# A change to a kernel

A Trainium2 kernel in raw Bass. Each change is traced through the code before it is run; then its result is given, and at the end why.

## The inputs

The reference program's inputs, by name, type and shape:

~~~text
x: float32 [16, 512, 256]
ctx_1024: float32 [16, 1601, 256]
mask_BxS2_bk0: bool [16, 1601]
L0_xattn_Wq: float32 [256, 256]
L0_xattn_Wkv: float32 [256, 512]
L0_xattn_Wp: float32 [256, 256]
L0_xattn_bp: float32 [256]
L0_xattn_ln_g: float32 [16]
L0_xattn_ln_b: float32 [16]
L0_ffn_U1: float32 [256, 64]
L0_ffn_V1: float32 [64, 1024]
L0_ffn_b1: float32 [1024]
L0_ffn_U2: float32 [1024, 64]
L0_ffn_V2: float32 [64, 256]
L0_ffn_b2: float32 [256]
L1_xattn_Wq: float32 [256, 16]
L1_xattn_bq: float32 [16]
L1_xattn_Wk: float32 [256, 16]
L1_xattn_bk: float32 [16]
L1_xattn_Wv: float32 [256, 16]
L1_xattn_bv: float32 [16]
L1_xattn_Wout: float32 [256, 256]
L1_xattn_bout: float32 [256]
L1_ffn_phi: float32 [256, 64, 32]
L1_ffn_W: float32 [64, 256, 256]
L1_ffn_b: float32 [64, 256]
~~~

## The kernel

This version passes the check below. Parts that the changes do not touch are left out, as marked.

~~~python
from contextlib import ExitStack
import concourse.bass as bass
from concourse import mybir
ALU = mybir.AluOpType
ACT = mybir.ActivationFunctionType
AX = mybir.AxisListType
F32 = mybir.dt.float32
BF16 = mybir.dt.bfloat16
I32 = mybir.dt.int32
P = 128
B, S, D = 16, 512, 256
NK = 1601
QT = S // P
KC = -(-NK // P)
KL = NK - (KC - 1) * P
H, HD = 16, 16
HG = 4
G = H // HG
NP = 6 * HD
NR = NP + 3
PW = -(-NK // 4)
RANK, FF = 64, 1024
FC = FF // P
A1 = 16
NS, SP_, NE = 2048, 32, 64
EPS = 1e-5
ROOT_SEED = 0x5F3759DF
NB = 5
HV = HD + 1
GV = HG * HV
STEPS = G * KC
GELU_C = 0.7978845608028654
GELU_A = 0.044715
def key_rows(c):
    return P if c < KC - 1 else KL
def chunks_of(n):
    return {0: range(0, 4), 2: range(4, 8), 3: range(8, 12), 4: range(12, 13)}[n]
def block_of(c):
    return (0, 2, 3, 4)[c // 4]
HEAD_BANK = (
    [("T", 0, 0), ("T", 0, 1)] + [("K", c) for c in range(4)] + [("kv1", 0), ("T", 1, 0), ("T", 1, 1), ("Q", 0), ("Q", 1)]
    + [("X", 0, 0), ("X", 0, 1), ("T", 2, 0), ("T", 2, 1)] + [("K", c) for c in range(4, 8)]
    + [("kv1", 1), ("X", 1, 0), ("X", 1, 1), ("T", 3, 0), ("T", 3, 1), ("K", 8), ("K", 9), ("X", 2, 0), ("K", 10),
       ("X", 2, 1), ("K", 11), ("kv1", 2), ("T", 4, 0), ("K", 12), ("kv1", 3), ("X", 3, 0), ("X", 3, 1), ("X", 4, 0)])
HEAD_PACE = 0.82
def woven():
    at = []
    def put(pos, of, *label):
        at.append((pos, len(at), of, label))
    head = {}
    for i, label in enumerate(HEAD_BANK):
        head[label] = i * HEAD_PACE
    head["X", 4, 0] += 2.0
    for label, pos in head.items():
        put(pos, 1, *label)
# ... lines 56 to 64 stand in the diff
    for label, pos in head.items():
        if label[0] == "X":
            put(pos + 1.0, 1, "stX", *label[1:])
    put(head["T", 0, 1] + 0.5, 1, "ld", 2)
    put(head["T", 1, 1] + 0.5, 1, "ld", 3)
    put(head["T", 2, 1] + 0.5, 1, "ld", 4)
    put(head["T", 3, 1] + 0.5, 2, "ld", 1)
    put(head["T", 4, 0] + 0.5, 2, "ld", 0)
    put(head["X", 4, 0] + 1.2, 1, "ldS", 0)
    put(head["X", 4, 0] + 2.2, 1, "ldS", 1)
    put(40.4, 1, "ldS", 2)
    put(40.7, 1, "ldV", 0)
    put(0.5, 0, "ldS", 3)
    put(0.6, 0, "ldV", 1)
    put(14.5, 0, "ldV", 2)
    put(27.5, 0, "ldV", 3)
    put(0.0, -1, "ldX")
    put(1.4, -1, "base", 1)
    put(4.0, -1, "attnT", 0)
    put(4.34, -1, "attnT", 1)
    put(5.34, -1, "proj", 0)
    put(5.67, -1, "proj", 1)
    put(6.34, -1, "res", 1, 0)
    put(6.67, -1, "res", 1, 1)
    for t in range(QT):
        put((6.67, 7.0, 7.34, 7.67)[t], -1, "bns", 1, t)
        put((25.34, 25.7, 26.0, 26.34)[t], -1, "bns", 2, t)
        put((44.0, 44.34, 45.0, 45.34)[t], -1, "bns", 3, t)
    put(8.0, -1, "lnv", 1)
    put(8.01, -1, "lna", 1)
    put(8.02, -1, "base", 2)
    put(9.67, -1, "xT", 1, 0)
    put(10.0, -1, "xT", 1, 1)
    put(10.34, -1, "u1")
    for f in range(FC):
        put((11.0, 11.34, 11.67, 12.0, 15.9, 16.67, 17.67, 18.67)[f], -1, "V1", f)
        put((11.34, 11.67, 12.67, 13.67, 16.34, 17.34, 18.34, 19.34)[f], -1, "gpre", f)
        put((12.34, 13.34, 14.0, 14.67, 18.0, 19.0, 20.0, 21.0)[f], -1, "gtanh", f)
        put((12.35, 13.35, 14.01, 14.68, 18.01, 19.01, 20.01, 21.01)[f], -1, "gpost", f)
        put((15.67, 16.34, 17.34, 18.34, 20.0, 21.0, 22.0, 23.0)[f], -1, "U2", f)
    put(23.67, -1, "pT2")
    put(24.34, -1, "v2", 0)
    put(24.67, -1, "v2", 1)
    put(25.0, -1, "res", 2, 0)
    put(25.67, -1, "res", 2, 1)
    put(26.67, -1, "lnv", 2)
    put(26.68, -1, "lna", 2)
    put(26.69, -1, "base", 3)
    put(28.34, -1, "xT", 2, 0)
    put(28.67, -1, "xT", 2, 1)
    put(29.34, -1, "q1")
    put(0.34, -1, "km")
    put(0.7, -1, "kc")
    put(2.0, -1, "v1")
    put(2.5, -1, "v1e")
    put(3.0, -1, "cov")
    put(3.5, -1, "cove")
    put(30.0, -1, "cq")
    put(30.67, -1, "cqe")
    put(31.34, -1, "cs")
    put(32.0, -1, "cse")
    put(32.01, -1, "sgp")
    put(33.0, -1, "qs")
    put(33.67, -1, "qaT")
    put(34.34, -1, "q1a")
    for c in range(KC):
        put(35.0 + 0.5 * c, -1, "s1", c)
    for k in range(4):
        put((36.95, 38.95, 40.95, 41.95)[k], -1, "pv1", k)
    put(42.34, -1, "o1")
    for t in range(QT):
        put((43.0, 43.34, 44.0, 44.34)[t], -1, "out", t)
        put((43.67, 44.0, 44.67, 45.0)[t], -1, "res", 3, t)
    put(45.67, -1, "lnv", 3)
    put(45.68, -1, "lna", 3)
    put(47.67, -1, "xT", 3, 0)
    put(48.0, -1, "xT", 3, 1)
    put(49.0, -1, "st3")
    table = [[[] for _ in range(3)] for _ in range(STEPS)]
    for pos, _, of, label in sorted(at):
        s = int(pos)
        table[s][min(int((pos - s) * 3 + 0.02), 2)].append((of, label))
    return table
# ... lines 148 to 154 stand in the diff
    "pT2": ("t_act",), "q1": ("t_mm", "t_act"), "kc": ("kc_ready",), "km": ("km_ready",), "cov": ("t_mm",), "cove": ("t_dve",), "cq": ("t_mm",),
    "cqe": ("t_dve",), "cs": ("t_mm",), "cse": ("sc_var",), "sgp": ("sc_inv",), "qs": ("t_dve",), "qaT": ("t_mm",), "q1a": ("t_dve",), "v1": ("t_mm",), "v1e": ("t_dve",),
    "pv1": ("t_mm",), "o1": ("t_act",), "out": ("t_mm",), "res": ("t_dve",), "bns": ("ln_sum",), "lnv": ("ln_var",),
    "lna": ("xn_ready",), "base": ("based",)}
def plane_buffer(b, at, label):
    return (at[("pl_ready", b) + ("X",) + label[1:]] - 1) % 2
def landed(b, label, at):
    name = label[0]
    if name == "ld":
        return [(f"cin_loaded{label[1] % 2}", 16)]
    if name == "stX":
        return [(f"pl_stored{plane_buffer(b, at, label)}", 32 if label[1] == 4 else 16)]
    if name == "ldS":
        return [(f"st_loaded{label[1]}", 16 * 12)]
    if name == "ldV":
        return [(f"va_loaded{label[1] % 2}", 16)]
    return [(n, v) for n, v in {"stV": [("v_stored", 16)], "stkv1": [("kv1_stored", 16)],
                                "ldX": [("xw_loaded", 16), ("kv1_loaded", 16)], "st3": [("x_stored", 48)]}.get(name, [])]
def counted():
    value, at = {}, {}
    for it in range(-2, B + 1):
        for s in range(STEPS):
            for place in WOVEN[s]:
                for of, label in place:
                    b = it + of
                    if not 0 <= b < B:
                        continue
                    if label[0] == "s1":
                        names = ("h_full", "h_free") if label[1] % 2 == 0 else ("t_mm", "t_act")
                    else:
                        names = SIGNALS.get(label[0], ())
                    for name in names:
                        value[name] = value.get(name, 0) + 1
                        at[(name, b) + label] = value[name]
                    for name, n in landed(b, label, at):
                        value[name] = value.get(name, 0) + n
                        at[(name, b) + label] = value[name]
    return at
AT = counted()
def at(name, b, *label):
    return AT[(name, b) + label]
PIECES = [5] * 12 + [4]
# ... lines 197 to 231 left out
PLANES = {AT[("pl_ready", k[1], "X") + k[3:]] - 1: v for k, v in AT.items() if k[0].startswith("pl_stored")}
SETUP_DVE = 41
SETUP_POOL = 8
def stage_one(nc, x, ctx_d, mask, w, x3_d, xn_d, xnT_d, ident, psum):
    with ExitStack() as st:
        sb = lambda name, shape, dt=F32: st.enter_context(nc.sbuf_tensor(name, shape, dt))
        sem = lambda name: st.enter_context(nc.semaphore(name))
        bank = [psum[:, i, :] for i in range(8)]
        S_BANK, M_BANK, V_BANK, H_BANK, T_BANK = (0, 1), (2, 3), 4, 5, (6, 7)
# ... lines 241 to 266 left out
        kraw = sb("kraw", [P, 2, 4, D])
        sq = sb("sq", [P, 4, D])
        ssq = sb("ssq", [P, 4, H])
# ... lines 270 to 279 left out
        qst = [sb(f"qst{g}", [P, HG, S], BF16) for g in range(G)]
        vaug = sb("vaug", [P, 2, KC, GV])
        probs = sb("probs", [P, 8, S])
        mx = sb("mx", [P, 2, HG * QT, 4])
        nmx = sb("nmx", [P, HG * QT])
        nT = sb("nT", [HG * QT, 3, P], BF16)
        nr = sb("nr", [HG * QT, P])
        o_sb = sb("o_sb", [P, S])
        rec = sb("rec", [P, QT * HG])
        attn = sb("attn", [P, QT, D])
        xw = sb("xw", [P, QT, D])
        xn = sb("xn", [P, QT, D])
        xnT = sb("xnT", [P, 2, S])
        bst = sb("bst", [P, QT, 6])
        mv = sb("mv", [P, QT, 2])
        rs = sb("rs", [P, QT])
        pT = sb("pT", [P, S])
        hx = sb("hx", [P, 4, S])
        g_a = sb("g_a", [P, S])
        gt = sb("gt", [P, S])
        kv1T = sb("kv1T", [P, NK])
        kva = sb("kva", [P, KC, 3 * A1])
        kmean = sb("kmean", [A1, 1])
        cov = sb("cov", [A1, A1])
        q1T = sb("q1T", [A1, S])
        qa = sb("qa", [P, QT, 2 * A1])
        ksum = sb("ksum", [2 * A1, 4, 4])
        onec = sb("onec", [A1, 1])
        qvar = sb("qvar", [P, QT])
        sg = sb("sg", [P, QT])
        powers = sb("powers", [P, 3])
        rs3 = sb("rs3", [P, QT])
        q1a = g_a[:, :]
        cq = gt[0:A1, :]
        gts = [g_a, gt]
        weights_in = sem("weights_in")
        ident_made = sem("ident_made")
        setup_dve = sem("setup_dve")
        setup_pool = sem("setup_pool")
        setup_pe = sem("setup_pe")
        cin_loaded = [sem(f"cin_loaded{i}") for i in range(2)]
        ln0_var = sem("ln0_var")
# ... lines 322 to 328 stand in the diff
        pl_stored = [sem(f"pl_stored{i}") for i in range(2)]
        v_stored = sem("v_stored")
        kv1_stored = sem("kv1_stored")
        st_loaded = [sem(f"st_loaded{g}") for g in range(G)]
        va_loaded = [sem(f"va_loaded{i}") for i in range(2)]
        m_full = sem("m_full")
        m_free = sem("m_free")
        max_made = sem("max_made")
        nm_ready = sem("nm_ready")
        nm_loaded = sem("nm_loaded")
        s_full = sem("s_full")
        s_exp = sem("s_exp")
        pv_mm = sem("pv_mm")
        o_copied = sem("o_copied")
        attn_rec = sem("attn_rec")
        xw_loaded = sem("xw_loaded")
        kv1_loaded = sem("kv1_loaded")
        based = sem("based")
        t_mm = sem("t_mm")
        t_act = sem("t_act")
        t_dve = sem("t_dve")
        ln_sum = sem("ln_sum")
        ln_var = sem("ln_var")
        xn_ready = sem("xn_ready")
        g_pre = sem("g_pre")
        g_tanh = sem("g_tanh")
        g_post = sem("g_post")
        sc_var = sem("sc_var")
        kc_ready = sem("kc_ready")
        km_ready = sem("km_ready")
        sc_inv = sem("sc_inv")
        pool_step = sem("pool_step")
        dve_step = sem("dve_step")
        x_stored = sem("x_stored")
        def woven_steps(it, steps, s, place):
            for of, label in WOVEN[s][place]:
                b = it + of
                if 0 <= b < B and label[0] in steps:
                    steps[label[0]](b, *label[1:])
        def alone(it, steps):
            for s in range(STEPS):
                for place in range(3):
                    woven_steps(it, steps, s, place)
        block = st.enter_context(nc.Block())
        @block.sync
        def _(sp):
# ... lines 375 to 399 left out
            loads.append((kraw[0:B, :, :, :].rearrange("p a b c -> p (a b c)").bitcast(I32)[:, 0:NK], mask))
            for dst, src in loads:
                sp.dma_start(dst, src, allow_slow_non_contiguous=True).then_inc(weights_in, 16)
            assert len(loads) == NLOAD
            def load_block(b, n):
                i = n % 2
                prev = {0: (b - 1, 4, 0), 1: (b - 1, 3, 1), 2: (b, 0, 1), 3: (b, 1, 1), 4: (b, 2, 1)}[n]
                if prev[0] >= 0:
                    sp.wait_ge(h_full, at("h_full", prev[0], "T", *prev[1:]))
# ... lines 409 to 412 left out
                else:
                    c0 = chunks_of(n)[0]
                    sp.dma_start(cin[:, i, :, :], ctx_d[b, c0 * P:(c0 + 4) * P, :].rearrange(
                        "(c p) d -> p c d", p=P)).then_inc(cin_loaded[i], 16)
            def store_values(b, i):
                n = (0, 2, 3, 4)[i]
                c0, c1 = chunks_of(n)[0], chunks_of(n)[-1] + 1
                sp.wait_ge(h_free, at("h_free", b, "K", c1 - 1))
                sp.dma_start(v_d[b].rearrange("g p e -> p g e")[:, :, c0 * GV:c1 * GV],
                             vst[:, :, 0:c1 - c0, :, :].rearrange("p g c j d -> p g (c j d)")).then_inc(v_stored, 16)
            def store_keys_one(b, i):
                n = min(S, NK - i * S)
                sp.wait_ge(h_free, at("h_free", b, "kv1", i))
                sp.dma_start(kv1_d[b][:, i * S:i * S + n], kv1s[:, 0:n]).then_inc(kv1_stored, 16)
            def store_planes(b, n, h):
                done = at("pl_ready", b, "X", n, h)
                i = (done - 1) % 2
                sp.wait_ge(pl_ready, done)
# ... lines 431 to 436 left out
                else:
                    c0 = chunks_of(n)[0] * P
# ... lines 439 to 458 left out
            def load_tail(b):
# ... lines 460 to 462 left out
                if b >= 1:
                    sp.wait_ge(h_full, at("h_full", b - 1, "s1", KC - 1))
                sp.wait_ge(kv1_stored, at("kv1_stored", b, "stkv1", 3))
                sp.dma_start(kv1T[0:2 * A1, :], kv1_d[b]).then_inc(kv1_loaded, 16)
            def store_tail(b):
                sp.wait_ge(t_dve, at("t_dve", b, "res", 3, QT - 1))
                sp.dma_start(x3_d[b].rearrange("(p t) d -> p t d", t=QT), xw[:, :, :]).then_inc(x_stored, 16)
                sp.wait_ge(xn_ready, at("xn_ready", b, "lna", 3))
# ... lines 471 to 476 left out
                    sp.dma_start(qst[n % G][96 + r:97 + r, :, :].rearrange("o j (t q) -> o (j t) q", q=P),
                                 nT[:, r, :]).then_inc(nm_loaded, 16)
            steps = {"ld": load_block, "stV": store_values, "stkv1": store_keys_one, "stX": store_planes,
                     "ldS": load_stacks, "ldV": load_values, "ldX": load_tail, "st3": store_tail}
            sp.wait_ge(setup_dve, SETUP_DVE + 1)
            sp.wait_ge(setup_pool, SETUP_POOL)
            alone(-2, steps)
            alone(-1, steps)
            load_maxima(0)
            for b in range(B):
                for s in range(STEPS):
                    n, c = b * G + s // KC, s % KC
                    if c == MAX_STEP + 1 and n + 1 < B * G:
                        load_maxima(n + 1)
                    for place in range(3):
                        woven_steps(b, steps, s, place)
            alone(B, steps)
            sp.wait_ge(x_stored, at("x_stored", B - 1, "st3"))
        @block.gpsimd
        def _(pool):
            pool.memset(ident[:, :], 0.0).then_inc(ident_made, 1)
            pool.wait_ge(ident_made, 1)
            pool.affine_select(out=ident[:, :], in_=ident[:, :], compare_op=ALU.not_equal, fill=1.0,
                               base=0, pattern=[[-1, P]], channel_multiplier=1).then_inc(ident_made, 1)
            pool.wait_ge(ident_made, 2)
            for g in range(G):
                pool.memset(kst[g][96:NR, :, :], 1.0).then_inc(setup_pool, 1)
                pool.wait_ge(setup_pool, g + 1)
            pool.memset(vst[:, :, :, :, :], 1.0).then_inc(setup_pool, 1)
            for i, e in enumerate((-0.5, 0.5, -1.0)):
                pool.memset(powers[:, i:i + 1], e).then_inc(setup_pool, 1)
            pool.wait_ge(setup_pool, SETUP_POOL)
            pool.wait_ge(setup_dve, SETUP_DVE + 1)
            count = [0]
            def link(ins):
                count[0] += 1
                ins.then_inc(pool_step, 1)
                pool.wait_ge(pool_step, count[0])
            def first_norm(b):
                pool.wait_ge(ln0_var, at("ln0_var", b, "ln0v"))
                link(pool.tensor_scalar(rs0[:, :], mv0[:, :, 1], EPS, None, ALU.add))
                link(pool.tensor_tensor(rs0[:, :], rs0[:, :], powers[:, 0:1].broadcast_to((P, QT)), ALU.pow))
                for t in range(QT):
# ... lines 520 to 533 stand in the diff
                z, r, t = ssq[:, 0:m, :], rstd[:, n % 2, 0:m, :], root[:, 0:m, :]
                for _ in range(3):
                    link(pool.tensor_tensor(t, r, r, ALU.mult))
                    link(pool.tensor_tensor(t, t, z, ALU.mult))
                    link(pool.tensor_scalar(t, t, -0.5, 1.5, ALU.mult, ALU.add))
                    link(pool.tensor_tensor(r, r, t, ALU.mult))
                src = kraw[:, n % 2, 0:m, :].rearrange("p c (h d) -> p c h d", h=H)
                pool.tensor_tensor(src, src, r[:, :, :, None].broadcast_to((P, m, H, HD)),
                                   ALU.mult).then_inc(kn_ready, 1)
            def planes(b, n, h):
                done = at("pl_ready", b, "X", n, h)
                i, m = (done - 1) % 2, S if n < 4 else 2 * KL
                pool.wait_ge(h_free, at("h_free", b, "X", n, h))
                link(pool.tensor_tensor(xk[:, i, 0:m], xk[:, i, 0:m], pl[:, i, 0, 0:m], ALU.subtract))
                link(pool.tensor_copy(pl[:, i, 1, 0:m], xk[:, i, 0:m]))
                pool.tensor_tensor(pl[:, i, 2, 0:m], xk[:, i, 0:m], pl[:, i, 1, 0:m],
                                   ALU.subtract).then_inc(pl_ready, 1)
            def base(b, k):
                if k == 1:
                    pool.wait_ge(xw_loaded, at("xw_loaded", b, "ldX"))
                else:
                    pool.wait_ge(xn_ready, at("xn_ready", b, "lna", k - 1))
                bias = (bpr, b2r, bor)[k - 1]
                pool.tensor_tensor(xw[:, :, :], xw[:, :, :], bias[:, None, :].broadcast_to((P, QT, D)),
                                   ALU.add).then_inc(based, 1)
            def normalised(b, k):
                pool.wait_ge(ln_var, at("ln_var", b, "lnv", k))
                if k == 1 and b >= 1:
                    pool.wait_ge(x_stored, at("x_stored", b - 1, "st3"))
                link(pool.tensor_scalar(rs[:, :], mv[:, :, 1], EPS, None, ALU.add))
                link(pool.tensor_tensor(rs[:, :], rs[:, :], powers[:, 0:1].broadcast_to((P, QT)), ALU.pow))
                for t in range(QT):
                    ins = pool.tensor_scalar(xn[:, t, :], xw[:, t, :], mv[:, t, 0:1], rs[:, t:t + 1],
                                             ALU.subtract, ALU.mult)
                ins.then_inc(xn_ready, 1)
            def gelu_inside(b, f):
                pool.wait_ge(t_act, at("t_act", b, "V1", f))
                n = at("g_pre", b, "gpre", f)
                if n >= 3:
                    pool.wait_ge(g_post, n - 2)
                t, h = gts[f % 2][:, :], hx[:, f % 4, :]
                link(pool.tensor_tensor(t, h, h, ALU.mult))
                link(pool.tensor_scalar(t, t, GELU_A, 1.0, ALU.mult, ALU.add))
                pool.tensor_tensor(t, t, h, ALU.mult).then_inc(g_pre, 1)
            def gelu_outside(b, f):
                pool.wait_ge(g_tanh, at("g_tanh", b, "gtanh", f))
                t, h = gts[f % 2][:, :], hx[:, f % 4, :]
                link(pool.tensor_tensor(t, t, h, ALU.mult))
                pool.tensor_tensor(h, h, t, ALU.add).then_inc(g_post, 1)
            def keys_centred(b):
                pool.wait_ge(kv1_loaded, at("kv1_loaded", b, "ldX"))
                pool.wait_ge(km_ready, at("km_ready", b, "km"))
                pool.tensor_scalar(kv1T[0:A1, :], kv1T[0:A1, :], kmean[:, 0:1], None, ALU.subtract).then_inc(kc_ready, 1)
            def score_inverse(b):
                pool.wait_ge(sc_var, at("sc_var", b, "cse"))
# ... lines 589 to 595 stand in the diff
        @block.tensor
        def _(pe):
            mm = nc.tensor.matmul
            tr = nc.tensor.transpose
            pe.wait_ge(ident_made, 2)
            pe.wait_ge(setup_dve, SETUP_DVE)
            pe.wait_ge(setup_pool, SETUP_POOL)
            mf = hx[:, :, :].rearrange("p a b -> p (a b)")
            for c in range(KC):
                m = key_rows(c)
                last = tr(bank[0][0:m, B * c:B * c + B], mf[0:B, c * P:c * P + m], ident[0:B, 0:B])
            last.then_inc(setup_pe, 1)
            pe.wait_ge(setup_dve, SETUP_DVE + 1)
            hb = bank[H_BANK]
            b6, b7 = bank[T_BANK[0]], bank[T_BANK[1]]
            def head_bank(b, *label):
                n = at("h_full", b, *label)
                if n >= 2:
                    pe.wait_ge(h_free, n - 1)
            def transpose_in(b, n, h):
                i = n % 2
                head_bank(b, "T", n, h)
                if n == 1:
                    pe.wait_ge(xn0_ready, at("xn0_ready", b, "ln0a"))
                else:
                    pe.wait_ge(cin_loaded[i], at(f"cin_loaded{i}", b, "ld", n))
                if n < 4:
                    for a in range(4):
                        last = tr(hb[:, a * P:(a + 1) * P], cin[:, i, a, h * P:(h + 1) * P], ident[:, :])
                else:
                    for h in range(2):
                        last = tr(hb[:, h * KL:(h + 1) * KL], cin[0:KL, i, 0, h * P:(h + 1) * P], ident[0:KL, 0:KL])
                last.then_inc(h_full, 1)
            def keys_values(b, c):
                n, m = block_of(c), key_rows(c)
                a = c - chunks_of(n)[0]
                head_bank(b, "K", c)
                for k in range(2):
                    last = mm(hb[0:m, :], cT[:, n % 2, k, a * P:a * P + m], wkv[:, k, :], start=(k == 0), stop=(k == 1))
                last.then_inc(h_full, 1)
            def queries(b, i):
                head_bank(b, "Q", i)
                for a in range(2):
                    for k in range(2):
                        last = mm(hb[:, a * D:(a + 1) * D], cT[:, 1, k, (2 * i + a) * P:(2 * i + a + 1) * P], wq[:, k, :],
                                  start=(k == 0), stop=(k == 1))
                last.then_inc(h_full, 1)
            def layer_one_keys(b, i):
                n, m = (0, 2, 3, 4)[i], min(S, NK - i * S)
                head_bank(b, "kv1", i)
                for k in range(2):
                    last = mm(hb[0:2 * A1, 0:m], w1kv[:, k, :], cT[:, n % 2, k, 0:m], start=(k == 0), stop=(k == 1))
                last.then_inc(h_full, 1)
            def transpose_heads(b, n, h):
                head_bank(b, "X", n, h)
                pe.wait_ge(kn_ready, at("kn_ready", b, "kn", n))
                if n < 4:
                    for a in range(4):
                        last = tr(hb[:, a * P:(a + 1) * P], kraw[:, n % 2, a, h * P:(h + 1) * P], ident[:, :])
                else:
                    for h in range(2):
                        last = tr(hb[:, h * KL:(h + 1) * KL], kraw[0:KL, 0, 0, h * P:(h + 1) * P], ident[0:KL, 0:KL])
                last.then_inc(h_full, 1)
# ... lines 659 to 716 left out
            def transpose_x(b, k, h):
                pe.wait_ge(xn_ready, at("xn_ready", b, "lna", k))
# ... lines 719 to 777 left out
            def layer_one_scores(b, c):
                m = key_rows(c)
                if c % 2 == 0:
                    head_bank(b, "s1", c)
                    to, signal = hb, h_full
# ... lines 783 to 789 left out
            def layer_one_weigh(b, k):
                es = range(4 * k, min(4 * k + 4, KC))
                for e in es:
                    if e % 2 == 0:
                        pe.wait_ge(h_free, at("h_free", b, "s1", e))
# ... lines 795 to 808 left out
            steps = {"T": transpose_in, "K": keys_values, "Q": queries, "kv1": layer_one_keys, "X": transpose_heads,
# ... lines 810 to 813 left out
            alone(-1, steps)
# ... lines 815 to 820 left out
            for b in range(B):
                for s in range(STEPS):
                    g, c = s // KC, s % KC
                    n = b * G + g
                    pieces = iter(pieces_of(b * STEPS + s))
                    def piece():
                        for p in pieces:
                            row_piece(*p)
                            break
                    score_columns(b, g, c, 0)
                    piece()
                    if c == OUT_STEP and n >= 1:
                        heads_out(n - 1)
                    if c == MAX_STEP and n + 1 < B * G:
                        maxima(n + 1)
                    woven_steps(b, steps, s, 0)
                    piece()
                    score_columns(b, g, c, 1)
                    piece()
                    woven_steps(b, steps, s, 1)
                    score_columns(b, g, c, 2)
                    piece()
                    woven_steps(b, steps, s, 2)
                    score_columns(b, g, c, 3)
                    piece()
                    if c >= 1:
                        weigh_values(n, c - 1)
                    elif n >= 1:
                        weigh_values(n - 1, KC - 1)
                    piece()
            weigh_values(B * G - 1, KC - 1)
            heads_out(B * G - 1)
            alone(B, steps)
        @block.scalar
        def _(act):
            fn = nc.scalar.activation
            hb = bank[H_BANK]
            b6, b7 = bank[T_BANK[0]], bank[T_BANK[1]]
            act.wait_ge(setup_dve, SETUP_DVE + 1)
            act.wait_ge(setup_pool, SETUP_POOL)
            def transposed_in(b, n, h):
                act.wait_ge(h_full, at("h_full", b, "T", n, h))
                if n < 4:
                    fn(cT[:, n % 2, h, :], hb, ACT.Copy).then_inc(h_free, 1)
# ... lines 865 to 870 stand in the diff
                act.wait_ge(h_full, at("h_full", b, "K", c))
# ... lines 872 to 881 stand in the diff
                if (b, i) != (0, 0):
                    act.wait_ge(kv1_stored, at("kv1_stored", b, "stkv1", i) - 16)
                fn(kv1s[:, 0:m], hb[0:2 * A1, 0:m], ACT.Identity, bias=bkv[:, 0:1],
                   accum_out=ksum[:, b % 4, i:i + 1]).then_inc(h_free, 1)
            def transposed_heads(b, n, h):
                done = at("pl_ready", b, "X", n, h)
                i, m = (done - 1) % 2, S if n < 4 else 2 * KL
                act.wait_ge(h_full, at("h_full", b, "X", n, h))
                if done >= 3:
                    act.wait_ge(pl_ready, done - 2)
                    act.wait_ge(pl_stored[i], planes_before(done - 1))
                fn(xk[:, i, 0:m], hb[:, 0:m], ACT.Identity, bias=bcol[:, 0:1], scale=gcol[:, 0:1])
                fn(pl[:, i, 0, 0:m], hb[:, 0:m], ACT.Identity, bias=bcol[:, 0:1], scale=gcol[:, 0:1]).then_inc(h_free, 1)
            def exponentials(b, g, c, j):
                m, k = key_rows(c), STEPS * b + KC * g + c
                act.wait_ge(s_full, 4 * k + j + 1)
                if j == 0 and k >= 2:
                    act.wait_ge(pv_mm, k - 1)
                fn(probs[0:m, 4 * (k % 2) + j, :], bank[S_BANK[j % 2]][0:m, :], ACT.Exp,
                   scale=float(HD) ** 0.5).then_inc(s_exp, 1)
            def heads_copied(n):
                act.wait_ge(pv_mm, KC * (n + 1))
                if n >= 1:
                    act.wait_ge(m_full, RING["out", n - 1] + 1)
                fn(o_sb[:, :], bank[V_BANK], ACT.Copy).then_inc(o_copied, 1)
            def to_xnT(b, h, *label):
                act.wait_ge(t_mm, at("t_mm", b, *label))
                if label[0] == "attnT" and b >= 1:
                    act.wait_ge(x_stored, at("x_stored", b - 1, "st3"))
                fn(xnT[:, h, :], (b6, b7)[h], ACT.Copy).then_inc(t_act, 1)
            def ffn_rank(b):
                act.wait_ge(t_mm, at("t_mm", b, "u1"))
                fn(pT[0:RANK, :], b6[0:RANK, :], ACT.Copy).then_inc(t_act, 1)
            def ffn_up(b, f):
                act.wait_ge(t_mm, at("t_mm", b, "V1", f))
                fn(hx[:, f % 4, :], b7 if f in (1, 3) else b6, ACT.Identity, bias=b1c[:, f:f + 1]).then_inc(t_act, 1)
            def gelu_tanh(b, f):
                act.wait_ge(g_pre, at("g_pre", b, "gpre", f))
                fn(gts[f % 2][:, :], gts[f % 2][:, :], ACT.Tanh, scale=GELU_C).then_inc(g_tanh, 1)
            def ffn_rank_out(b):
                act.wait_ge(t_mm, at("t_mm", b, "U2", FC - 1))
                fn(pT[0:RANK, :], b7[0:RANK, :], ACT.Copy, scale=0.5).then_inc(t_act, 1)
            def layer_one_queries(b):
                act.wait_ge(t_mm, at("t_mm", b, "q1"))
                fn(q1T[0:A1, :], b6[0:A1, :], ACT.Identity, bias=bq[:, 0:1], scale=1.0 / A1).then_inc(t_act, 1)
            def layer_one_exp(b, c):
# ... lines 928 to 930 left out
                if c % 2 == 0:
                    act.wait_ge(h_full, at("h_full", b, "s1", c))
                    src, signal = hb, h_free
                else:
                    act.wait_ge(t_mm, at("t_mm", b, "s1", c))
                    src, signal = b6, t_act
                fn(hx[0:m, c % 4, :], src[0:m, :], ACT.Exp, bias=maskb[0:m, c, b:b + 1]).then_inc(signal, 1)
            def layer_one_copied(b):
                act.wait_ge(t_mm, at("t_mm", b, "pv1", 3))
                fn(pT[:, :], b7, ACT.Copy).then_inc(t_act, 1)
            steps = {"T": transposed_in, "K": keys_values, "Q": queries, "kv1": layer_one_keys, "X": transposed_heads,
# ... lines 942 to 944 left out
            alone(-1, steps)
            for b in range(B):
                for s in range(STEPS):
# ... lines 948 to 952 left out
                    woven_steps(b, steps, s, 0)
                    exponentials(b, g, c, 1)
                    woven_steps(b, steps, s, 1)
                    exponentials(b, g, c, 2)
                    woven_steps(b, steps, s, 2)
                    exponentials(b, g, c, 3)
            heads_copied(B * G - 1)
            alone(B, steps)
        @block.vector
        def _(dve):
            v = nc.vector
            hb = bank[H_BANK]
# ... lines 965 to 979 left out
            setup(v.memset(maskb[:, :, :], 0.0))
            setup(v.memset(mean_w[:, :, :], 0.0))
            dve.wait_ge(weights_in, 16 * NLOAD)
            mf = hx[:, :, :].rearrange("p a b -> p (a b)")
            setup(v.tensor_copy(mf[0:B, 0:NK], kraw[0:B, :, :, :].rearrange("p a b c -> p (a b c)").bitcast(I32)[:, 0:NK]))
            for k in range(2):
                for n, wt in ((k, wq[:, k, :]), (2 + k, wkv[:, k, 0:D])):
                    wh = wt.rearrange("p (h d) -> p h d", h=H)
                    setup(v.tensor_reduce(mean_w[:, n, :], wh, AX.X, ALU.add))
                    setup(v.tensor_scalar(mean_w[:, n, :], mean_w[:, n, :], 1.0 / HD, None, ALU.mult))
                    setup(v.tensor_tensor(wh, wh, mean_w[:, n, :, None].broadcast_to((P, H, HD)), ALU.subtract))
            for j in range(4):
                setup(v.tensor_reduce(wst[32 * j:32 * j + A1, 0:D],
                                      probs[32 * j:32 * j + A1, :, :].rearrange("p a b -> p (a b)").rearrange(
                                          "p (h n) -> p n h", h=H), AX.X, ALU.add))
            dve.wait_ge(ident_made, 2)
            for j in range(4):
                setup(v.tensor_copy(wst[32 * j:32 * j + 32, D:D + 1],
                                    ident[32 * j:32 * j + 32, 32 * j + A1:32 * j + A1 + 1]))
            setup(v.tensor_scalar(bq[:, :], bq[:, :], 1.0 / A1, None, ALU.mult))
            setup(v.tensor_scalar(gcol[:, :], gcol[:, :], float(HD) ** 0.5, None, ALU.mult))
            setup(v.memset(kraw[:, :, :, :], 0.0))
            assert made[0] == SETUP_DVE, made
            dve.wait_ge(setup_pe, 1)
            v.tensor_scalar(maskb[:, 0:KC - 1, :], bank[0][:, 0:(KC - 1) * B].rearrange("p (c b) -> p c b", b=B),
                            -1e-32, None, ALU.mult)
            v.tensor_scalar(maskb[0:KL, KC - 1, :], bank[0][0:KL, (KC - 1) * B:KC * B],
                            -1e-32, None, ALU.mult).then_inc(setup_dve, 1)
            dve.wait_ge(setup_dve, SETUP_DVE + 1)
            dve.wait_ge(setup_pool, SETUP_POOL)
            count = [0]
            def link(ins):
                count[0] += 1
                ins.then_inc(dve_step, 1)
                dve.wait_ge(dve_step, count[0])
            def first_moments(b):
                dve.wait_ge(cin_loaded[1], at("cin_loaded1", b, "ld", 1))
                for t in range(QT):
                    ins = v.bn_stats(bst0[:, t, :], cin[:, 1, t, :])
                link(ins)
                for t in range(QT):
                    ins = v.bn_aggr(mv0[:, t, :], bst0[:, t, :])
# ... lines 1022 to 1028 stand in the diff
                link(v.tensor_scalar(t.bitcast(I32), z.bitcast(I32), 1, None, ALU.logical_shift_right))
                v.tensor_scalar(y.bitcast(I32), t.bitcast(I32), -1, ROOT_SEED, ALU.mult, ALU.add).then_inc(ssq_done, 1)
            def row_piece(n, u):
                r = RING["piece", n, u]
                dve.wait_ge(m_full, r + 1)
                v.tensor_reduce(mx[:, n % 2, u // 4, u % 4:u % 4 + 1], bank[M_BANK[r % 2]][:, 0:PW], AX.X,
                                ALU.max).then_inc(m_free, 1)
            def minus_maximum(n):
                r = RING["max", n]
                dve.wait_ge(m_free, RING["piece", n, 63] + 1)
                v.tensor_reduce(nmx[:, :], mx[:, n % 2, :, :], AX.X, ALU.max, negate=True).then_inc(max_made, 1)
            def maxima_rows(n):
                r = RING["max", n]
                src = bank[M_BANK[r % 2]][0:HG * QT, 0:P]
                dve.wait_ge(m_full, r + 1)
                if n >= 1:
                    dve.wait_ge(nm_loaded, 48 * n)
                link(v.tensor_copy(nT[:, 0, :], src))
                v.tensor_tensor(nr[:, :], src, nT[:, 0, :], ALU.subtract).then_inc(m_free, 1)
                dve.wait_ge(m_free, r + 1)
                link(v.tensor_copy(nT[:, 1, :], nr[:, :]))
                v.tensor_tensor(nT[:, 2, :], nr[:, :], nT[:, 1, :], ALU.subtract).then_inc(nm_ready, 1)
            def heads_out(n):
                g, r = n % G, RING["out", n]
                dve.wait_ge(m_full, r + 1)
                if g == 0 and n >= G:
                    dve.wait_ge(t_mm, at("t_mm", n // G - 1, "attnT", 1))
                o = bank[M_BANK[r % 2]].rearrange("p (t n) -> p t n", n=32)
                link(v.reciprocal(rec[:, :], o[:, :, HD]))
                v.tensor_tensor(
                    attn[:, :, HG * HD * g:HG * HD * (g + 1)].rearrange("p t (j d) -> p t j d", d=HD),
                    o[:, :, 0:HD].rearrange("p (t j) d -> p t j d", t=QT),
                    rec[:, :, None].broadcast_to((P, QT * HG, HD)).rearrange("p (t j) d -> p t j d", t=QT),
                    ALU.mult).then_inc(m_free, 1)
            def residual(b, k, i):
                dve.wait_ge(t_mm, at("t_mm", b, {1: "proj", 2: "v2", 3: "out"}[k], i))
                dve.wait_ge(based, at("based", b, "base", k))
                if k < 3:
                    half = xw[:, 2 * i:2 * i + 2, :].rearrange("p t d -> p (t d)")
                    v.tensor_tensor(half, (b6, b7)[i], half, ALU.add).then_inc(t_dve, 1)
                else:
                    src = (b6, b7)[i % 2]
                    link(v.reciprocal(rs3[:, i:i + 1], src[:, D:D + 1]))
                    v.scalar_tensor_tensor(out=xw[:, i, :], in0=src[:, 0:D], scalar=rs3[:, i:i + 1], in1=xw[:, i, :],
                                           op0=ALU.mult, op1=ALU.add).then_inc(t_dve, 1)
# ... lines 1074 to 1081 left out
            def keys_mean(b):
                dve.wait_ge(h_free, at("h_free", b, "kv1", 3))
                link(v.tensor_reduce(kmean[:, :], ksum[0:A1, b % 4, :], AX.X, ALU.add))
                v.tensor_scalar(kmean[:, :], kmean[:, :], 1.0 / NK, None, ALU.mult).then_inc(km_ready, 1)
            def covariance(b):
                dve.wait_ge(t_mm, at("t_mm", b, "cov"))
                v.tensor_scalar(cov[:, :], b6[0:A1, 0:A1], 1.0 / (NK - 1), None, ALU.mult).then_inc(t_dve, 1)
            def covariance_queries(b):
                dve.wait_ge(t_mm, at("t_mm", b, "cq"))
                v.tensor_tensor(cq, b7[0:A1, :], q1T[:, :], ALU.mult).then_inc(t_dve, 1)
# ... lines 1092 to 1094 left out
            def scale_queries(b):
                dve.wait_ge(sc_inv, at("sc_inv", b, "sgp"))
                v.tensor_tensor(qa[:, :, 0:A1], b6[:, A1:(QT + 1) * A1].rearrange("p (t d) -> p t d", d=A1),
                                sg[:, :, None].broadcast_to((P, QT, A1)), ALU.mult).then_inc(t_dve, 1)
# ... lines 1099 to 1106 left out
            steps = {"ln0v": first_moments, "ssq": square_sums, "res": residual, "bns": row_sums, "lnv": moments, "km": keys_mean, "cove": covariance,
                     "cqe": covariance_queries, "cse": score_variances, "qs": scale_queries, "q1a": scaled_queries, "v1e": layer_one_values}
            alone(-1, steps)
# ... lines 1110 to 1116 left out
            for b in range(B):
                for s in range(STEPS):
# ... lines 1119 to 1132 left out
                    woven_steps(b, steps, s, 0)
                    piece()
                    piece()
                    woven_steps(b, steps, s, 1)
                    piece()
                    woven_steps(b, steps, s, 2)
# ... lines 1139 to 1141 left out
            alone(B, steps)
def stage_two(nc, w, x3_d, xn_d, xnT_d, y_d, out, ident, psum):
# ... lines 1144 to 1152 left out
    with ExitStack() as st:
        sb = lambda name, shape, dt=F32: st.enter_context(nc.sbuf_tensor(name, shape, dt))
        sem = lambda name: st.enter_context(nc.semaphore(name))
# ... lines 1156 to 1260 left out
        def _(pool):
# ... lines 1262 to 1265 left out
            def normalise(n):
                d = disp[:, n % RING, :, :]
                pool.wait_ge(summed, n + 1)
                pool.tensor_tensor(d, d, rz[:, n % 2, None, :].broadcast_to((P, B, SL)),
                                   ALU.mult).then_inc(normed, 1)
# ... lines 1271 to 1370 left out
        def _(act):
            fn = nc.scalar.activation
            def evacuate(n, q):
# ... lines 1374 to 1377 left out
                fn(disp[:, n % RING, 4 * q:4 * q + 4, :].rearrange("p a n -> p (a n)"), bank[u % 4],
                   ACT.Copy).then_inc(l_copied, 1)
            def exponent(n):
                act.wait_ge(shifted, n + 1)
                d = disp[:, n % RING, :, :].rearrange("p b n -> p (b n)")
                fn(d, d, ACT.Exp).then_inc(exped, 1)
            def slots_out(g):
# ... lines 1385 to 1387 left out
                fn(slT[:, g % 2, :, :, :].rearrange("p a h n -> p (a h n)"), bank[4 + g % 2],
                   ACT.Copy).then_inc(sl_copied, 1)
# ... lines 1390 to 1415 left out
            for n in range(B * NSL):
# ... lines 1417 to 1421 left out
                fn(ex[n % 4], bank[n % 2], ACT.Exp).then_inc(c_exp, 1)
# ... lines 1423 to 1431 left out
        def _(dve):
            v = nc.vector
            v.memset(negs[:, :, :], -3.0e38).then_inc(negs_made, 1)
            def front(n):
                dve.wait_ge(l_copied, 4 * n + 4)
                d = disp[:, n % RING, :, :]
                base = 5 * n
# ... lines 1439 to 1441 left out
                v.tensor_reduce(mxs[:, :], d, AX.X, ALU.max).then_inc(front_step, 1)
                dve.wait_ge(front_step, base + 1)
                v.tensor_tensor(mtree[:, 0:4, :], mtree[:, 0:4, :], mtree[:, 4:8, :], ALU.max).then_inc(front_step, 1)
                dve.wait_ge(front_step, base + 3)
                v.tensor_tensor(mtree[:, 0:2, :], mtree[:, 0:2, :], mtree[:, 2:4, :], ALU.max).then_inc(front_step, 1)
                dve.wait_ge(front_step, base + 4)
                v.tensor_tensor(bm[:, :], mtree[:, 0, :], mtree[:, 1, :], ALU.max).then_inc(front_step, 1)
                dve.wait_ge(front_step, base + 5)
# ... lines 1450 to 1453 left out
            def back(n):
                dve.wait_ge(exped, n + 1)
                d = disp[:, n % RING, :, :]
                base = 4 * n
                v.tensor_tensor(stree[:, :, :], d[:, 0:8, :], d[:, 8:16, :], ALU.add).then_inc(back_step, 1)
                dve.wait_ge(back_step, base + 1)
                v.tensor_tensor(stree[:, 0:4, :], stree[:, 0:4, :], stree[:, 4:8, :], ALU.add).then_inc(back_step, 1)
                dve.wait_ge(back_step, base + 2)
                v.tensor_tensor(stree[:, 0:2, :], stree[:, 0:2, :], stree[:, 2:4, :], ALU.add).then_inc(back_step, 1)
                dve.wait_ge(back_step, base + 3)
# ... lines 1464 to 1466 left out
                dve.wait_ge(back_step, base + 4)
# ... lines 1468 to 1491 left out
            v.tensor_scalar(ngp[:, :, :, 0], negs[:, :, :], -1.0, None, ALU.mult).then_inc(ng_step, 1)
            dve.wait_ge(ng_step, TILES + 1)
            v.scalar_tensor_tensor(out=ngr[:, :, :], in0=negs[:, :, :], scalar=-1.0, in1=ngp[:, :, :, 0],
                                   op0=ALU.mult, op1=ALU.subtract).then_inc(ng_step, 1)
# ... lines 1496 to 1511 left out
            def finish(b):
# ... lines 1513 to 1518 left out
                for t in range(QT):
                    ins = v.scalar_tensor_tensor(out=x3[b % 2][:, t, :], in0=bank[4 + t][:, 0:D],
                                                 scalar=rc[:, b % 2, t:t + 1], in1=x3[b % 2][:, t, :],
                                                 op0=ALU.mult, op1=ALU.add)
# ... lines 1523 to 1553 left out
~~~

## The check

Each version is built for the chip and then run in the instruction-level simulator with its race detector on. The run must end, and the outputs must be finite and agree with the reference within bounds. A version can fail by a data race, a semaphore race, a deadlock, NaN or inf, wrong values, a read of memory that it has not written, or a refusal by the build. The simulator fills memory that was never written with NaN and refuses most reads of bytes that still belong to an earlier tile.

## Change 1, to the kernel above

~~~diff
--- before.py
+++ after.py
@@ -56,9 +56,8 @@
     put(2.0, 1, "ln0v")
     put(2.34, 1, "ln0a")
     for n, done in ((0, ("K", 3)), (1, ("Q", 1)), (2, ("K", 7)), (3, ("K", 11)), (4, ("K", 12))):
-        put(head[done] + 0.01, 1, "sq", n)
-        put(head[done] + 1.3, 1, "ssq", n)
-        put(head[done] + 1.32, 1, "kn", n)
+        put(head[done] + 0.7, 1, "ssq", n)
+        put(head[done] + 0.72, 1, "kn", n)
     for i, n in enumerate((0, 2, 3, 4)):
         put(head["K", chunks_of(n)[-1]] + 0.6, 1, "stV", i)
         put(head["kv1", i] + 0.6, 1, "stkv1", i)
@@ -148,7 +147,7 @@
 WOVEN = woven()
 SIGNALS = {
     "T": ("h_full", "h_free"), "K": ("h_full", "h_free"), "Q": ("h_full", "h_free"), "kv1": ("h_full", "h_free"),
-    "X": ("h_full", "h_free", "pl_ready"), "sq": ("sq_done",), "ssq": ("ssq_done",), "kn": ("kn_ready",),
+    "X": ("h_full", "h_free", "pl_ready"), "ssq": ("ssq_done",), "kn": ("kn_ready",),
     "ln0v": ("ln0_var",), "ln0a": ("xn0_ready",),
     "attnT": ("t_mm", "t_act"), "proj": ("t_mm",), "v2": ("t_mm",), "xT": ("t_mm", "t_act"), "u1": ("t_mm", "t_act"),
     "V1": ("t_mm", "t_act"), "gpre": ("g_pre",), "gtanh": ("g_tanh",), "gpost": ("g_post",), "U2": ("t_mm",),
@@ -322,7 +321,6 @@
         xn0_ready = sem("xn0_ready")
         h_full = sem("h_full")
         h_free = sem("h_free")
-        sq_done = sem("sq_done")
         ssq_done = sem("ssq_done")
         kn_ready = sem("kn_ready")
         pl_ready = sem("pl_ready")
@@ -520,14 +518,6 @@
                     ins = pool.tensor_scalar(cin[:, 1, t, :], cin[:, 1, t, :], mv0[:, t, 0:1], rs0[:, t:t + 1],
                                              ALU.subtract, ALU.mult)
                 ins.then_inc(xn0_ready, 1)
-            def squares(b, n):
-                m = 4 if n < 4 else 1
-                pool.wait_ge(h_free, at("h_free", b, "Q", 1) if n == 1 else at("h_free", b, "K", chunks_of(n)[-1]))
-                done = at("sq_done", b, "sq", n)
-                if done >= 2:
-                    pool.wait_ge(ssq_done, done - 1)
-                src = kraw[:, n % 2, 0:m, :]
-                pool.tensor_tensor(sq[:, 0:m, :], src, src, ALU.mult).then_inc(sq_done, 1)
             def scaled(b, n):
                 m = 4 if n < 4 else 1
                 pool.wait_ge(ssq_done, at("ssq_done", b, "ssq", n))
@@ -589,7 +579,7 @@
                 link(pool.tensor_tensor(sg[:, :], qvar[:, :], powers[:, 1:2].broadcast_to((P, QT)), ALU.pow))
                 link(pool.tensor_scalar(sg[:, :], sg[:, :], 1e-8, None, ALU.add))
                 pool.tensor_tensor(sg[:, :], sg[:, :], powers[:, 2:3].broadcast_to((P, QT)), ALU.pow).then_inc(sc_inv, 1)
-            steps = {"ln0a": first_norm, "sq": squares, "kn": scaled, "X": planes, "base": base, "lna": normalised,
+            steps = {"ln0a": first_norm, "kn": scaled, "X": planes, "base": base, "lna": normalised,
                      "gpre": gelu_inside, "gpost": gelu_outside, "kc": keys_centred, "sgp": score_inverse}
             for it in range(-1, B + 1):
                 alone(it, steps)
@@ -865,6 +855,10 @@
                 else:
                     fn(cT[:, 0, :, 0:KL], hb[:, 0:2 * KL].rearrange("p (h k) -> p h k", h=2),
                        ACT.Copy).then_inc(h_free, 1)
+            def squares_free(b, n):
+                done = at("ssq_done", b, "ssq", n)
+                if done >= 2:
+                    act.wait_ge(ssq_done, done - 1)
             def keys_values(b, c):
                 n, m = block_of(c), key_rows(c)
                 a, i = c - chunks_of(n)[0], (0, 2, 3, 4).index(n)
@@ -872,10 +866,16 @@
                 if a == 0 and (b, i) != (0, 0):
                     act.wait_ge(v_stored, at("v_stored", b, "stV", i) - 16)
                 fn(vst[0:m, :, a, :, 0:HD], hb[0:m, D:2 * D].rearrange("p (g j d) -> p g j d", g=G, j=HG), ACT.Copy)
-                fn(kraw[0:m, n % 2, a, :], hb[0:m, 0:D], ACT.Copy).then_inc(h_free, 1)
+                fn(kraw[0:m, n % 2, a, :], hb[0:m, 0:D], ACT.Copy)
+                if a == 0:
+                    squares_free(b, n)
+                fn(sq[0:m, a, :], hb[0:m, 0:D], ACT.Square).then_inc(h_free, 1)
             def queries(b, i):
                 act.wait_ge(h_full, at("h_full", b, "Q", i))
-                fn(kraw[:, 1, 2 * i:2 * i + 2, :].rearrange("p a d -> p (a d)"), hb, ACT.Copy).then_inc(h_free, 1)
+                fn(kraw[:, 1, 2 * i:2 * i + 2, :].rearrange("p a d -> p (a d)"), hb, ACT.Copy)
+                if i == 0:
+                    squares_free(b, 1)
+                fn(sq[:, 2 * i:2 * i + 2, :].rearrange("p a d -> p (a d)"), hb, ACT.Square).then_inc(h_free, 1)
             def layer_one_keys(b, i):
                 m = min(S, NK - i * S)
                 act.wait_ge(h_full, at("h_full", b, "kv1", i))
@@ -1022,7 +1022,10 @@
                 ins.then_inc(ln0_var, 1)
             def square_sums(b, n):
                 m = 4 if n < 4 else 1
-                dve.wait_ge(sq_done, at("sq_done", b, "sq", n))
+                dve.wait_ge(h_free, at("h_free", b, "Q", 1) if n == 1 else at("h_free", b, "K", chunks_of(n)[-1]))
+                done = at("ssq_done", b, "ssq", n)
+                if done >= 2:
+                    dve.wait_ge(kn_ready, done - 1)
                 z, y, t = ssq[:, 0:m, :], rstd[:, n % 2, 0:m, :], root[:, 0:m, :]
                 link(v.tensor_reduce(z, sq[:, 0:m, :].rearrange("p c (h d) -> p c h d", h=H), AX.X, ALU.add))
                 link(v.tensor_scalar(z, z, HD * EPS, None, ALU.add))
~~~

### Trace

1. The diff, hunk by hunk.
- `woven`: the label "sq" goes; "ssq" and "kn" move to `head[done] + 0.7` and `+ 0.72`.
- `SIGNALS` and the semaphore list: `sq_done` goes.
- GpSimd: `squares` goes, with its waits on `h_free` and `ssq_done`, and leaves `steps`.
- ScalarE: the new `squares_free` waits on `ssq_done`. `keys_values` and `queries` write `sq` from `hb` (bank 5) with `ACT.Square`, and `h_free` moves to that instruction.
- VectorE: `square_sums` waits on `h_free` and `kn_ready`; it touches `sq`, `ssq`, `root`, `rstd`.

2. Who writes `sq` before the first read? The reduce reads `sq[:, 0:m, :]`, all 128 partitions. Iteration `it = -1` runs batch 0, since these labels have `of = 1`.
- n=0: K0 to K3 have `key_rows` 128 and write `sq[0:128, a, :]`, a = 0..3. The whole tensor is written.
- n=1: Q0 and Q1 write slots 0:2 and 2:4.
- n=4: KL = 1601 − 12·128 = 65, so K12 writes `sq[0:65, 0, :]`. The reduce with m = 1 also reads partitions 65..127, which hold the finite squares from K8.

Those rows scale `kraw[65:128, 0, 0, :]`, and `transpose_heads` reads only `kraw[0:KL, 0, 0, ...]` for n=4. No unwritten byte is read, and the stale rows reach no output.

3. Operands. `fn(sq[0:m, a, :], hb[0:m, 0:D], ACT.Square)` is [m, 256] fp32 from PSUM to SBUF; the query form is [128, 512] on both sides. The Trainium skill, "ScalarE: Activation LUTs", lists Square among the functions, with a 1 ULP budget. The values equal the old product of the `kraw` copy up to rounding. The three ScalarE instructions of `keys_values` read `hb` and write three different tensors, so none depends on its neighbour.

4. Positions, index × 0.82, as (step, place) with place = int(3·fraction + 0.02).
- K3: index 5, 4.10, (4,0). ssq0 4.80 and kn0 4.82, (4,2).
- Q0: index 9, 7.38, (7,1). Q1: 8.20, (8,0). ssq1 and kn1 8.90, 8.92, (8,2).
- X00: 9.02. K4: index 15, 12.30. K7: 14.76. ssq2 15.46, (15,1).
- X10 16.40, X11 17.22. K8: index 24, 19.68. X20 21.32, X21 22.96. K11: index 29, 23.78. ssq3 24.48, (24,1).
- K12: index 32, 26.24. ssq4 26.94, (26,2). X30 27.88. X40: 29.52 + 2 = 31.52.

The order per batch stays ssq0..ssq4, so `ssq_done` and `kn_ready` both count 5b + n + 1.

5. Can `sq` be overwritten under the reduce? `squares_free` waits for `ssq_done >= done - 1`. For b=0: K0 has done = 1, no wait; Q0 waits 1; K4 waits 2; K8 waits 3; K12 waits 4. For b=1, K0 waits 5. For b=15, K12 has done = 80 and waits 79. `ssq_done` rides on the last instruction of `square_sums`, behind the `link` on the reduce. Chunks with a > 0, and Q1, follow that wait in ScalarE's stream. The write is closed by `act.wait_ge(ssq_done, done - 1)`. The read is closed by `dve.wait_ge(h_free, ...)`, now incremented by the Square itself.

6. Waits that left with `squares`, on `ssq`, `root` and `rstd`. Before, `sq_done` for block n came after `scaled` for block n−1 in GpSimd's stream, which kept VectorE off `ssq` and `root`. Does anything replace it? `dve.wait_ge(kn_ready, done - 1)` does: for n=1 it waits 1, the last instruction of `scaled(0, 0)`, which follows twelve linked instructions. `rstd[:, n % 2]` is shared by n=4 and the next n=0; for b=1, n=0, done = 6 and the wait for 5 is `scaled(0, 4)`, the last reader of slot 0.

7. `kraw` written by ScalarE, read by GpSimd. The copy no longer carries `h_free`; the following Square does. The chain is copy, Square, `h_free`, VectorE's wait, `ssq_done`, `pool.wait_ge(ssq_done, ...)` in `scaled`. Does the Square's increment cover the copy? The Trainium skill, "PSUM — Partial Sum Buffer", states that ScalarE's queue is strict FIFO and that an increment attached to an engine instruction fires on its completion. The two instructions pass through one in-order queue, and the consumer sits two semaphores further on. The same increment releases `hb` to `head_bank`, and the Square is the last reader of the bank.

8. `kraw` overwritten too early? Slot 0 is rewritten by K4. TensorE runs `transpose_heads(b, 0, h)`, with its `kn_ready` wait, at 9.02 and 9.84; ScalarE waits on `h_full` for both before K4 at 12.30. Slot 1 is rewritten by K8 after X10 and X11. K12 follows X20 and X21. K0 of the next batch follows X40, and Q0 follows X31. Each rewrite is ordered through `act.wait_ge(h_full, ...)`.

9. Can the new waits close a cycle? Each is compared with its producer's position.
- ScalarE at Q0 (7,1) needs ssq0 (4,2); at K4 (12,0), ssq1 (8,2); at K8 (19,2), ssq2 (15,1); at K12 (26,0), ssq3 (24,1); at the next K0, ssq4 of the previous iteration.
- VectorE at ssq0 (4,2) needs ScalarE's K3 at (4,0); at (8,2), Q1 at (8,0); at (15,1), K7 at (14,2); at (24,1), K11 at (23,2); at (26,2), K12 at (26,0).
- VectorE's `kn_ready` wait at ssq4 (26,2) needs kn3 at (24,1). GpSimd's earlier items there wait on X21 (22.96) and the tail steps "base", "gpost" of lower positions.

All producers lie earlier in the sorted table, which every engine walks in one order.

10. Does moving "ssq" earlier block VectorE ahead of work that ScalarE needs first? The tight cases are (4,2), (8,2), (26,2). ScalarE reaches place 0 after the first exponential, which needs `s_full` and `pv_mm` from TensorE. TensorE issues K3 at place 0 after `score_columns(b, g, c, 0)` and at most one `piece()`. VectorE has passed place 0, two pieces, place 1 and one more piece before place 2, so it has freed more row pieces than TensorE needs there. For K7 at (14,2) and K11 at (23,2), VectorE is a full step on. The bodies of TensorE's `row_piece` and parts of the VectorE loop are left out. "kn" also moves earlier, away from its consumers X00 (9,0), X10, X20, X30 and X40. On GpSimd, kn0 at 4.82 and kn1 at 8.92 follow "lna" 1 at 8.01 in order, whose inputs sit at 8.0 or earlier.

11. Semaphores. `h_free` still gets one increment per label, so `AT` is unchanged for it, and all of them come from ScalarE. `kn_ready` comes from GpSimd alone, `ssq_done` from VectorE alone. No printed line still names `sq_done`. No SBUF or PSUM space is added.

12. Weighing. No certain fault was found. The riskiest new access is ScalarE's write of `sq` against VectorE's reduce of the block before, closed by `act.wait_ge(ssq_done, done - 1)`; next is VectorE's write of `ssq` and `root`, closed by `dve.wait_ge(kn_ready, done - 1)`. The remaining doubts are a report on the `kraw` copy that is signalled by its neighbour, and a cycle through the row-piece ring in unprinted lines. The forecast is that the version passes.

Verdict before the run: it passes the check (chance of passing: 85 in 100).

### Result

The version passed the check. It also gave the right result on a Trainium2 chip.

## Why change 1 passed

A near version failed with a data race:

~~~text
RaceCondition: Single-core race (core 0)
WRITE(ssq) without proper synchronization with prior op READ(ssq) which is Pool instruction #31, but this WRITE is only synchronized with Pool instructions through #21.
Prior Instruction I-2293 :  PL TensorTensor wait:S[pool_step]>=11 out=[dt.float32@root_set:[[64, 128], [1, 64]]] in=[dt.float32@root_set:[[64, 128], [1, 64]], dt.float32@ssq_set:[[64, 128], [1, 64]]] op=AluOpType.mult  update:S[pool_step]++1
Current Instruction I-44696 : DVE TensorReduce wait:S[h_free]>=11 out=[dt.float32@ssq_set:[[64, 128], [1, 64]]] in=[dt.float32@sq_set:[[1024, 128], [16, 64], [1, 16]]] op=AluOpType.add axis=AxisListType.X  update:S[dve_step]++1
~~~

From that version to this one:

~~~diff
--- before.py
+++ after.py
@@ -1024,4 +1024,7 @@
                 m = 4 if n < 4 else 1
                 dve.wait_ge(h_free, at("h_free", b, "Q", 1) if n == 1 else at("h_free", b, "K", chunks_of(n)[-1]))
+                done = at("ssq_done", b, "ssq", n)
+                if done >= 2:
+                    dve.wait_ge(kn_ready, done - 1)
                 z, y, t = ssq[:, 0:m, :], rstd[:, n % 2, 0:m, :], root[:, 0:m, :]
                 link(v.tensor_reduce(z, sq[:, 0:m, :].rearrange("p c (h d) -> p c h d", h=H), AX.X, ALU.add))
~~~

The weakest place was `ssq`, which VectorE's reduce in `square_sums` writes and GpSimd's `scaled` reads in each of its three rounds. In the earlier kernel `squares` for block n stood behind `scaled` for block n−1 in GpSimd's stream, so `dve.wait_ge(sq_done, ...)` kept VectorE back. The change removes `squares`, and `h_free` comes from ScalarE. `dve.wait_ge(kn_ready, done - 1)` restores the order: `kn_ready` rides on the last instruction of `scaled`, behind its twelve links.

The near version lacks that wait. Its reduce waits on `h_free>=11`; `("Q", 1)` is the eleventh entry of `HEAD_BANK`, so this is b=0, n=1. I-2293 waits on `pool_step>=11`, so it is link 12: two links in `first_norm`, eight in two rounds, then `pool.tensor_tensor(t, t, z, ALU.mult)` of round three, the last read of `ssq` in `scaled(0, 0)`. Pool #21 lies ten instructions earlier, likely the `xn0_ready` instruction. Here done = 2 and the wait for `kn_ready >= 1` covers that read.

The rule comes from the message: a write must be synchronized with an earlier read by another engine. The Trainium skill, "Trainium Architecture — The Big Picture", states that engines synchronize only through semaphores. The same wait guards `root` and `rstd`; `squares_free` guards `sq` (without it: not run).

The trace in hindsight. Step 6 decided it: it listed the order lost with `squares` and found `dve.wait_ge(kn_ready, done - 1)`. Step 12 ranked this second, behind `sq`.

Step 10 is false in "kn0 at 4.82 and kn1 at 8.92 follow "lna" 1 at 8.01": kn0 at (4,2) precedes it; only kn1 at (8,2) follows. It also overstates in "a full step on": ssq2 at (15,1) and ssq3 at (24,1) lie two places after K7 at (14,2) and K11 at (23,2), the same distance as in the cases it calls tight.

Step 10 rested on left-out lines, the row-piece bodies and parts of VectorE's loop. Step 7 inferred that the Square's `h_free` increment covers the `kraw` copy. The result settles both doubts for this version: the run ended, no race was reported, and the chip run gave the right result.

To carry over. When a step moves off an engine and its semaphore goes, list what that semaphore also ordered through the old engine's instruction stream, such as reads of buffers that the waiting engine overwrites next. Check that each such order is still covered, for example by a new wait on the reader's own signal.
